# Plain attention: softmax normalisation batched over four heads, with reciprocals routed through DRAM and the multiply moved to GpSimd

A Trainium2 kernel in raw Bass, reviewed for correctness before it was run.

## The reference

~~~python
import numpy as np
import jax
import jax.numpy as jnp
def _softmax(x, axis=-1):
    return jax.nn.softmax(x, axis=axis)
def _gelu(x):
    return jax.nn.gelu(x, approximate=True)
def _silu(x):
    return jax.nn.silu(x)
def _sigmoid(x):
    return jax.nn.sigmoid(x)
def _layernorm(x, axis=-1, eps=1e-05):
    m = jnp.mean(x, axis=axis, keepdims=True)
    v = jnp.var(x, axis=axis, keepdims=True)
    return (x - m) / jnp.sqrt(v + eps)
def _scatter_add(tgt, idx, src, axis=0):
    return tgt.at[idx].add(src)
def _segment_sum(src, seg, n):
    return jax.ops.segment_sum(src, seg, n)
kernel_name = 'mk_seq_preln_d1_jaxref_r4_8e2243'
def setup_inputs(seed: int=0):
    np.random.seed(seed)
    _w = jnp.asarray
    def _L0_attn_setup():
        import jax, jax.numpy as jnp
        import numpy as np
        B, S, H, NH, MRP = (4, 256, 256, 16, 64)
        DK = H // NH
        VOCAB = 2 * MRP + 1
        def _rel_idx(seq_len):
            r = jnp.arange(seq_len)
            dist = r[None, :] - r[:, None]
            return jnp.clip(dist, -MRP, MRP) + MRP
        key = jax.random.key(seed)
        ks = jax.random.split(key, 12)
        sc = 1.0 / np.sqrt(H)
        inp = {'x': jax.random.normal(ks[0], (B, S, H), jnp.float32), 'mask': jnp.ones((B, S), jnp.int32), 'Wq': jax.random.normal(ks[1], (H, H), jnp.float32) * sc, 'bq': jnp.zeros((H,), jnp.float32), 'Wk': jax.random.normal(ks[2], (H, H), jnp.float32) * sc, 'bk': jnp.zeros((H,), jnp.float32), 'Wv': jax.random.normal(ks[3], (H, H), jnp.float32) * sc, 'bv': jnp.zeros((H,), jnp.float32), 'Wo': jax.random.normal(ks[4], (H, H), jnp.float32) * sc, 'bo': jnp.zeros((H,), jnp.float32), 'embK': jax.random.normal(ks[5], (VOCAB, DK), jnp.float32), 'embV': jax.random.normal(ks[6], (VOCAB, DK), jnp.float32)}
        return inp
    _L0_attn_in = _L0_attn_setup()
    def _L0_ffn_setup():
        import jax, jax.numpy as jnp
        import numpy as np
        D = 256
        H = 16
        DK = D // H
        E = 8
        DFF = 4 * D
        TOPK = 2
        EPS = 1e-05
        def _layernorm(x, g, b):
            m = jnp.mean(x, axis=-1, keepdims=True)
            v = jnp.mean(jnp.square(x - m), axis=-1, keepdims=True)
            return (x - m) * jax.lax.rsqrt(v + EPS) * g + b
        key = jax.random.key(seed)
        ks = jax.random.split(key, 16)
        s_in = 1.0 / np.sqrt(D)
        s_ff = 1.0 / np.sqrt(DFF)
        return {'x': jax.random.normal(ks[0], (2, 512, D), dtype=jnp.float32), 'ln1_g': jnp.ones((D,), jnp.float32), 'ln1_b': jnp.zeros((D,), jnp.float32), 'w_qkv': jax.random.normal(ks[1], (D, 3 * D), jnp.float32) * s_in, 'b_qkv': jnp.zeros((3 * D,), jnp.float32), 'w_o': jax.random.normal(ks[2], (D, D), jnp.float32) * s_in, 'b_o': jnp.zeros((D,), jnp.float32), 'ln2_g': jnp.ones((D,), jnp.float32), 'ln2_b': jnp.zeros((D,), jnp.float32), 'gate_w': jax.random.normal(ks[3], (D, E), jnp.float32) * s_in, 'gate_b': jnp.zeros((E,), jnp.float32), 'W1': jax.random.normal(ks[4], (E, D, DFF), jnp.float32) * s_in, 'b1': jnp.zeros((E, DFF), jnp.float32), 'W2': jax.random.normal(ks[5], (E, DFF, D), jnp.float32) * s_ff, 'b2': jnp.zeros((E, D), jnp.float32)}
    _L0_ffn_in = _L0_ffn_setup()
    _d = {'L0_attn_x': _L0_attn_in['x'], 'L0_attn_mask': _L0_attn_in['mask'], 'L0_attn_Wq': _L0_attn_in['Wq'], 'L0_attn_bq': _L0_attn_in['bq'], 'L0_attn_Wk': _L0_attn_in['Wk'], 'L0_attn_bk': _L0_attn_in['bk'], 'L0_attn_Wv': _L0_attn_in['Wv'], 'L0_attn_bv': _L0_attn_in['bv'], 'L0_attn_Wo': _L0_attn_in['Wo'], 'L0_attn_bo': _L0_attn_in['bo'], 'L0_attn_embK': _L0_attn_in['embK'], 'L0_attn_embV': _L0_attn_in['embV'], 'L0_ffn_ln1_g': _L0_ffn_in['ln1_g'], 'L0_ffn_ln1_b': _L0_ffn_in['ln1_b'], 'L0_ffn_w_qkv': _L0_ffn_in['w_qkv'], 'L0_ffn_b_qkv': _L0_ffn_in['b_qkv'], 'L0_ffn_w_o': _L0_ffn_in['w_o'], 'L0_ffn_b_o': _L0_ffn_in['b_o'], 'L0_ffn_ln2_g': _L0_ffn_in['ln2_g'], 'L0_ffn_ln2_b': _L0_ffn_in['ln2_b'], 'L0_ffn_gate_w': _L0_ffn_in['gate_w'], 'L0_ffn_gate_b': _L0_ffn_in['gate_b'], 'L0_ffn_W1': _L0_ffn_in['W1'], 'L0_ffn_b1': _L0_ffn_in['b1'], 'L0_ffn_W2': _L0_ffn_in['W2'], 'L0_ffn_b2': _L0_ffn_in['b2']}
    _x0 = _d['L0_attn_x']
    _d['L0_attn_x'] = jax.random.normal(jax.random.fold_in(jax.random.key(seed), 1), (2, 2048, 256), dtype=_x0.dtype)
    del _x0
    return _d
def reference(L0_attn_x, L0_attn_mask, L0_attn_Wq, L0_attn_bq, L0_attn_Wk, L0_attn_bk, L0_attn_Wv, L0_attn_bv, L0_attn_Wo, L0_attn_bo, L0_attn_embK, L0_attn_embV, L0_ffn_ln1_g, L0_ffn_ln1_b, L0_ffn_w_qkv, L0_ffn_b_qkv, L0_ffn_w_o, L0_ffn_b_o, L0_ffn_ln2_g, L0_ffn_ln2_b, L0_ffn_gate_w, L0_ffn_gate_b, L0_ffn_W1, L0_ffn_b1, L0_ffn_W2, L0_ffn_b2):
    def _L0_attn_ref(x, mask, Wq, bq, Wk, bk, Wv, bv, Wo, bo, embK, embV):
        import jax, jax.numpy as jnp
        import numpy as np
        B, S, H, NH, MRP = (4, 256, 256, 16, 64)
        DK = H // NH
        VOCAB = 2 * MRP + 1
        def _rel_idx(seq_len):
            r = jnp.arange(seq_len)
            dist = r[None, :] - r[:, None]
            return jnp.clip(dist, -MRP, MRP) + MRP
        nb, seq_len, _ = x.shape
        idx = _rel_idx(seq_len)
        rk = embK[idx]
        rv = embV[idx]
        def proj(W, b):
            return (x @ W.T + b).reshape(nb, seq_len, NH, DK).transpose(0, 2, 1, 3)
        q = proj(Wq, bq)
        k = proj(Wk, bk)
        v = proj(Wv, bv)
        logits = jnp.einsum('bhqd,bhkd->bhqk', q, k) + jnp.einsum('bhqd,qkd->bhqk', q, rk)
        w = jax.nn.softmax(logits, axis=-1)
        out = jnp.einsum('bhqk,bhkd->bhqd', w, v) + jnp.einsum('bhqk,qkd->bhqd', w, rv)
        out = out.transpose(0, 2, 1, 3).reshape(nb, seq_len, NH * DK)
        return out @ Wo.T + bo
    def _L0_ffn_ref(x, ln1_g, ln1_b, w_qkv, b_qkv, w_o, b_o, ln2_g, ln2_b, gate_w, gate_b, W1, b1, W2, b2):
        import jax, jax.numpy as jnp
        import numpy as np
        D = 256
        H = 16
        DK = D // H
        E = 8
        DFF = 4 * D
        TOPK = 2
        EPS = 1e-05
        def _layernorm(x, g, b):
            m = jnp.mean(x, axis=-1, keepdims=True)
            v = jnp.mean(jnp.square(x - m), axis=-1, keepdims=True)
            return (x - m) * jax.lax.rsqrt(v + EPS) * g + b
        B, S, _ = x.shape
        h = _layernorm(x, ln1_g, ln1_b)
        qkv = h @ w_qkv + b_qkv
        q, k, v = jnp.split(qkv, 3, axis=-1)
        q = q.reshape(B, S, H, DK)
        k = k.reshape(B, S, H, DK)
        v = v.reshape(B, S, H, DK)
        scores = jnp.einsum('bqhd,bkhd->bhqk', q, k) / np.sqrt(DK)
        attn = jax.nn.softmax(scores, axis=-1)
        o = jnp.einsum('bhqk,bkhd->bqhd', attn, v).reshape(B, S, D)
        x = x + o @ w_o + b_o
        h = _layernorm(x, ln2_g, ln2_b).reshape(B * S, D)
        logits = h @ gate_w + gate_b
        topv, topi = jax.lax.top_k(logits, TOPK)
        gw = jax.nn.softmax(topv, axis=-1)
        ew = jnp.sum(jax.nn.one_hot(topi, E, dtype=h.dtype) * gw[..., None], axis=1)
        hid = jax.nn.relu(jnp.einsum('td,edf->etf', h, W1) + b1[:, None, :])
        out_e = jnp.einsum('etf,efd->etd', hid, W2) + b2[:, None, :]
        moe = jnp.einsum('etd,te->td', out_e, ew)
        return x + moe.reshape(B, S, D)
    x = L0_attn_x
    x = x + _L0_attn_ref(_layernorm(x, axis=-1), L0_attn_mask, L0_attn_Wq, L0_attn_bq, L0_attn_Wk, L0_attn_bk, L0_attn_Wv, L0_attn_bv, L0_attn_Wo, L0_attn_bo, L0_attn_embK, L0_attn_embV)
    x = x + _L0_ffn_ref(_layernorm(x, axis=-1), L0_ffn_ln1_g, L0_ffn_ln1_b, L0_ffn_w_qkv, L0_ffn_b_qkv, L0_ffn_w_o, L0_ffn_b_o, L0_ffn_ln2_g, L0_ffn_ln2_b, L0_ffn_gate_w, L0_ffn_gate_b, L0_ffn_W1, L0_ffn_b1, L0_ffn_W2, L0_ffn_b2)
    return x
_drawn_inputs = setup_inputs
def setup_inputs(seed=0):
    import zlib
    import numpy as np
    out = dict(_drawn_inputs(seed))
    spreads = {'L0_attn_bq': (0.0, 0.1),
     'L0_attn_bk': (0.0, 0.8),
     'L0_attn_bv': (0.0, 0.1),
     'L0_attn_bo': (0.0, 0.1),
     'L0_ffn_ln1_g': (1.0, 0.2),
     'L0_ffn_ln1_b': (0.0, 0.1),
     'L0_ffn_b_qkv': (0.0, 0.1),
     'L0_ffn_b_o': (0.0, 0.1),
     'L0_ffn_ln2_g': (1.0, 0.2),
     'L0_ffn_ln2_b': (0.0, 0.1),
     'L0_ffn_gate_b': (0.0, 0.1),
     'L0_ffn_b1': (0.0, 0.371),
     'L0_ffn_b2': (0.0, 0.271)}
    factors = {}
    for name, (base, spread) in spreads.items():
        noise = np.random.default_rng([zlib.crc32(name.encode()), seed]).standard_normal(out[name].shape)
        drawn = base * np.exp(spread * noise) if base else spread * noise
        out[name] = jnp.asarray(drawn.astype(out[name].dtype))
    for name, factor in factors.items():
        out[name] = (out[name] * factor).astype(out[name].dtype)
    return out
~~~

## The kernel before

This version passed the check below.

Parts that the change does not touch are left out, as marked.

~~~python
import numpy as np
import concourse.bass as bass
import concourse.mybir as mybir
from contextlib import ExitStack
F32 = mybir.dt.float32
BF16 = mybir.dt.bfloat16
F32R = mybir.dt.float32r
ACT = mybir.ActivationFunctionType
ALU = mybir.AluOpType
AX = mybir.AxisListType
P = 128
D = 256
CH = D // P
NH = 16
DK = D // NH
NB = 2
S = 2048
T = NB * S
NT = S // P
MRP = 64
NE = 8
DFF = 4 * D
FC = DFF // P
G = 512
TPG = G // P
NG = T // G
EPS = 1e-5
Q_PART = (0, 0, 0, 1, 1, 2)
K_PART = (0, 1, 2, 0, 1, 0)
KR = len(Q_PART) * DK
NM = 3
# ... lines 32 to 35 left out
class Sem:
    def __init__(self, ctx, nc, name, credit):
        self.h = ctx.enter_context(nc.semaphore(name))
# ... lines 39 to 58 left out
def ident_and_ones(nc, ident):
    with ExitStack() as ctx:
        s_zero, s_ident = sems = [ctx.enter_context(nc.semaphore(n)) for n in ("s_zero", "s_ident")]
# ... lines 62 to 70 left out
def transposed_weight(nc, name, w_dram, out_sb, ident):
    with ExitStack() as ctx:
        raw = ctx.enter_context(nc.sbuf_tensor(name + "_raw", [P, CH, D], F32))
        ps = ctx.enter_context(nc.psum_tensor(name + "_ps", [P, CH, D], F32))
        s_load, s_tr, s_out = sems = [ctx.enter_context(nc.semaphore(name + n)) for n in ("_load", "_tr", "_out")]
# ... lines 76 to 92 left out
def ln_proj_stage(nc, mode, src, ident, weights, cols, v_bias, dram, gain=None, save_ln=None,
# ... lines 94 to 96 left out
    NPT, LAG = (2, 1) if halves else (3, 2)
    NS = 2 if two_ln else 1
    attn = mode != "gate"
    units = cols if attn else []
    NU = len(units)
    with ExitStack() as ctx:
        def sb(name, shape, dt=F32):
            return ctx.enter_context(nc.sbuf_tensor(f"{mode}_{name}", shape, dt))
        def ps(name, shape):
            return ctx.enter_context(nc.psum_tensor(f"{mode}_{name}", shape, F32))
# ... lines 107 to 203 left out
        LN_STEPS, VE_STEP = 7 * NS, 4
        PER = -(-LN_STEPS // (NU + LAG)) if NU else LN_STEPS
# ... lines 206 to 366 left out
U = 4
HEADS = NB * NH
NROT = 15
NZ = 2 * NROT + 1
W = 2 * P
def attention_stage(nc, rel, ident, sel, qd, kd, vd, o_rows, rel_tabs=None):
# ... lines 373 to 386 left out
    NR = len(ring)
    RPRO = 8 if rel else 0
    used = [k != "R" for k, _, _ in ring]
    use_no = [sum(used[:n]) for n in range(NR)]
    NUSE = sum(used)
    NP = 4
    place = {(k, c): n for n, (k, c, _) in enumerate(ring)}
    chunk_end = [place["W" if rel else "E", c] for c in range(4)]
    NSTEP = NR // 2
    EARLY = 64 * 5 // NSTEP
    def banks_until(step):
        return 64 * (step + 1) // NSTEP
    M_STEP = next(n for n in range(NSTEP) if banks_until(n) >= 64 - EARLY) + 1
    M_COPY = banks_until(M_STEP) - (64 - EARLY)
    A_AT = (1, 2, 2, 2, 8)
    FINALS = (2, 3, 4, 5)
# ... lines 403 to 408 left out
    with ExitStack() as ctx:
        def sb(name, shape, dt=F32):
            return ctx.enter_context(nc.sbuf_tensor(f"{tag}_{name}", shape, dt))
        def ps(name, shape):
            return ctx.enter_context(nc.psum_tensor(f"{tag}_{name}", shape, F32))
# ... lines 414 to 466 left out
        NLD = 2 * 6 if not rel else 18
# ... lines 468 to 511 left out
        def trip_r(sp, t, p, c, n):
# ... lines 513 to 515 left out
            for side in range(2):
                sp.dma_start(rows(dr_r, p % 2, side, 4 * c, 4), src[:, :, side, :]).then_inc(s_rw[c].h, 16)
            wait_all(sp, (s_rw[c], 32 * (t + 1)),
                     (s_amax, 64 * (t - 1) + 16 * (c + 1)))
            for side, i0, m, k0, k1 in window_pieces(c):
                sp.dma_start(delta[:, side, i0:i0 + m, k0:k1], skew(dr_r, p % 2, side, i0, m, k0, k1)
                             ).then_inc(s_dr[c].h, 16)
        def DR(c):
            return 16 * len(window_pieces(c))
# ... lines 525 to 535 left out
        def send_m(sp, t, p):
            s_mr.wait(sp, t + 1)
            sp.dma_start(qs[KR:KR + NM, p % U, :], mrow[:, :]).then_inc(s_mq.h, 16)
        def store_o(sp, t):
            b, h = head(t + HEADS - U)
            row, col = ready(sp, b * S), ready(sp, h * DK)
            s_nf.wait(sp, t + 1)
            sp.dma_start(o_rows[bass.ds(row, S), bass.ds(col, U * DK)].rearrange("(i q) c -> q i c", q=P),
                         ob[:, :, :]).then_inc(s_ob.h, 16)
        @blk.sync
        def _(sp):
            give_credits(sp, sems)
            for b in range(NB):
                if rel:
                    sp.dma_start(vall[:, b, 0:NROT, :], vd[b * S + 64:b * S + 64 + NROT * P, :].rearrange(
                        "(z p) c -> p z c", p=P)).then_inc(s_vall.h, 16)
                    sp.dma_start(vall[0:64, b, NROT, :], vd[(b + 1) * S - 64:(b + 1) * S, :]).then_inc(s_vall.h, 16)
                    sp.dma_start(vall[64:P, b, NROT, :], vd[b * S:b * S + 64, :]).then_inc(s_vall.h, 16)
                else:
                    sp.dma_start(vall[:, b, :, :], vd[b * S:(b + 1) * S, :].rearrange(
# ... lines 556 to 582 left out
            store_o(sp, HEADS)
            s_ob.wait(sp, 16 * (HEADS // U + 1))
            if rel:
                for c in range(4):
                    s_dr[c].wait(sp, DR(c) * (HEADS + 2))
                    s_pr[c].wait(sp, 32 * HEADS)
        NV = 5 if rel else 1
        NINIT = 9 if rel else 6
# ... lines 591 to 615 left out
        def _(pool):
            s_vall.wait(pool, 16 * NB * (3 if rel else 1))
            s_init.wait(pool, NINIT)
            lay_v(pool, 0, 0)
            with pool.Fori(0, HEADS // U) as it:
                for p in range(U):
                    lay_v(pool, U * it + p + 1, p + 1)
        def amax(dve, t, p, u):
# ... lines 624 to 629 left out
            if rel and k == 0:
                s_dr[i // 4].wait(dve, DR(i // 4) * (t + 1))
                if i % 4 == 0:
                    c = i // 4
# ... lines 634 to 644 left out
        def f_done(eng, t):
            s_fm.wait(eng, t + 1)
        def window_max(dve, t, p, i):
            s_sw.wait(dve, 2 * NT * t + 2 * i + 2)
            dve.reduce_max(pm[:, p % 2, i, 4:5], sw[:, p % 2, i, :], AX.X).then_inc(s_wm.h, 1)
        MS = 8
# ... lines 651 to 677 left out
        def add_rel_v(dve, t, p, c):
# ... lines 679 to 681 left out
            dve.tensor_tensor(out=dst, in0=psO[half, :], in1=dst, op=ALU.add).then_inc(s_fa.h, 1)
        def divide(dve, t, p, stores_before):
            col = (p - 1) % U * DK
            if col == 0:
                s_ob.wait(dve, 16 * stores_before)
            f_done(dve, t)
            s_nf.wait(dve, t)
            dve.reciprocal(rec[:, :], psF[:, :, DK]).then_inc(s_rec.h, 1)
            s_rec.wait(dve, t + 1)
            dve.tensor_tensor(out=ob[:, :, col:col + DK], in0=psF[:, :, 0:DK],
                              in1=rec[:, :].rearrange("p (i a) -> p i a", a=1).to_broadcast([P, NT, DK]),
                              op=ALU.mult).then_inc(s_nf.h, 1)
        @blk.vector
        def _(dve):
            dve.memset(vs[:, :, :, :], 0.0).then_inc(s_init.h, 1)
            s_init.wait(dve, 1)
            dve.memset(vs[:, :, :, DK:DK + 1], 1.0).then_inc(s_init.h, 1)
            dve.memset(zs[KR:KR + NM, :, :], 1.0).then_inc(s_init.h, 1)
            dve.memset(ot[:, :, :], 1.0).then_inc(s_init.h, 1)
            dve.memset(ob[:, :, :], 0.0).then_inc(s_init.h, 1)
            dve.memset(mp_all[:, NM * NT:P], 0.0).then_inc(s_init.h, 1)
            if rel:
                dve.memset(skp[:, :, :, :], 0.0).then_inc(s_init.h, 1)
                dve.memset(delta[:, 0, 0, 0:64], 0.0).then_inc(s_init.h, 1)
                dve.memset(delta[:, 1, NT - 1, 64:P], 0.0).then_inc(s_init.h, 1)
            s_init.wait(dve, NINIT)
            for u in range(64):
                amax(dve, 0, 0, u)
# ... lines 710 to 734 left out
            divide(dve, HEADS, 0, 0)
            s_nf.wait(dve, HEADS + 1)
        def copy_out(act, n, kind, release):
            s_fl.wait(act, n + 1)
# ... lines 739 to 742 left out
        def release_ring(eng, t, n):
# ... lines 744 to 748 left out
            if kind == "R":
                s_rw[c].wait(eng, 32 * (tt + 2 + 1))
            else:
                s_us.wait(eng, NUSE * tt + use_no[m] + 1)
# ... lines 753 to 756 left out
        def evacuate_o(act, t, p, c):
            s_us.wait(act, NUSE * t + use_no[chunk_end[c]] + 1)
            f_done(act, t - 1)
            act.activation(ot[:, p % 2, c * G:(c + 1) * G], psO[:, :], ACT.Copy).then_inc(s_oev.h, 1)
        @blk.scalar
        def _(act):
            s_init.wait(act, NINIT)
            if rel:
                for n in range(RPRO):
                    copy_out(act, n, "R", lambda: n >= NP and s_rw[n % 4].wait(act, 32 * (n // 4)))
                for c in range(4):
                    s_rw[c].wait(act, 64)
            for n in range(2):
                copy_out(act, At(0, n), ring[n][0], lambda: None)
# ... lines 771 to 784 left out
        def a_unit(pe, t, p, u):
# ... lines 786 to 792 left out
            pe.matmul(psA[:, u % 2, :], qs[0:KR, p % U, i * P:(i + 1) * P], zs[0:KR, p % U, z0:z0 + G],
                      start=True, stop=True).then_inc(s_a.h, 1)
        class Head:
            def __init__(self, it, k):
                self.it, self.value = it, U * it + k
        def m_transpose(pe, tv):
            s_m.wait(pe, MS * (tv + 1))
            s_nf.wait(pe, tv)
            pe.transpose(psF[:, 0:4, :].rearrange("p a b -> p (a b)"), mp_all[:, :], ident[:, :]
                         ).then_inc(s_mt.h, 1)
# ... lines 803 to 882 left out
        def finals(pe, t, p, c):
# ... lines 884 to 891 left out
            if c == 3:
                last.then_inc(s_fm.h, 1)
        @blk.tensor
        def _(pe):
            s_init.wait(pe, NINIT)
            if rel:
                for n in range(RPRO):
# ... lines 899 to 939 left out
                    use(pe, At(HEADS, n), *ring[n], HEADS, 0)
            for c in range(4):
                finals(pe, HEADS, 0, c)
PR = 3 * DK
NP2 = 2
Q2 = (0, 0, 1)
K2 = (0, 1, 0)
AHEAD = 12
LEAD = 8
EVAC = 21
STEPS = 16
BANKS = 64
TURNS = 34
F_STEP, M_STEP = 2, 11
ORDER = "assaOsaas"
def body_turns():
    out, halves = [], 0
    for k in range(STEPS):
        for item in ORDER:
            if item == "O" and k in (F_STEP, M_STEP):
                out.append(("F" if k == F_STEP else "M", None))
            elif item == "a":
                if halves % 2 == 0:
                    out.append(("A", AHEAD + halves // 2))
                halves += 1
    assert len(out) == TURNS and halves == 64
    return out
def plain_attention(nc, ident, sel, qd, kd, vd, ot_rows):
    body = body_turns()
    units = [n for n, (kind, _) in enumerate(body) if kind == "A"]
    first = [("A", a) for a in range(32)] + [("M", None)] + [("A", 32 + a) for a in range(AHEAD)]
    PT = len(first)
    A0, NA = 32 + AHEAD, 32
    NPR = 16
    with ExitStack() as ctx:
        def sb(name, shape, dt=F32):
            return ctx.enter_context(nc.sbuf_tensor(f"pa_{name}", shape, dt))
        def ps(name, shape):
            return ctx.enter_context(nc.psum_tensor(f"pa_{name}", shape, F32))
        sems = []
        def sem(name, credit=256):
            sems.append(Sem(ctx, nc, f"pa_{name}", credit))
            return sems[-1]
        qs = sb("qs", [P, U, S], F32R)
        zs = sb("zs", [P, U, S], F32R)
        vall = sb("vall", [P, NB, NT, D])
        vs = sb("vs", [P, 2, NT, 32])
        pr = sb("p", [P, NPR, G])
        ot = sb("ot", [P, 2, S])
        selD = sb("selD", [P, 32])
        pm = sb("pm", [P, 2, BANKS])
        nm = sb("nm", [P, NT])
        mrow = sb("mrow", [NT, NP2, P], F32R)
        rec = sb("rec", [P, G])
        ob = sb("ob", [P, 2, G])
        psA = [ps(f"psA{n}", [P, 2, G]) for n in range(2)]
        psS = ps("psS", [P, 3, G])
        psO = ps("psO", [P, G])
        s_one, s_init, s_vall, s_v = sem("s_one"), sem("s_init"), sem("s_vall"), sem("s_v")
        s_qz = [sem(f"s_qz{i}") for i in range(U)]
        s_a, s_am, s_nm, s_mt, s_mh, s_mr, s_mq = (sem(n) for n in
            ("s_a", "s_am", "s_nm", "s_mt", "s_mh", "s_mr", "s_mq"))
        s_fl, s_ex, s_us, s_oev = (sem(n) for n in ("s_fl", "s_ex", "s_us", "s_oev"))
        s_fm, s_rec, s_nf = (sem(n) for n in ("s_fm", "s_rec", "s_nf"))
        s_ob = [sem(f"s_ob{i}") for i in range(2)]
        ctx.callback(clear_semaphores, nc, sems)
        blk = ctx.enter_context(nc.Block())
        NLD = 4 * len(Q2)
        NINIT = 4
        lead = 3
        def head(t):
            n = t % HEADS
            return n // NH, n % NH
        def a_no(t, n):
            return A0 + NA * t + sum(m < n for m in units)
        def slot(i):
            return 1 if i % BANKS == BANKS - 1 else i % BANKS % 3
        def before(i):
            return max(j for j in range(i - 4, i) if slot(j) == slot(i))
        def released(engine, t, n):
# ... lines 1020 to 1024 left out
            elif kind == "F":
                s_nf.wait(engine, t + 1)
            else:
                s_mr.wait(engine, t + 2)
        @blk.sync
        def _(sp):
            def load_stacks(t, p):
# ... lines 1032 to 1035 left out
                for half in range(2):
                    for parts, dst, src in ((Q2, qs, qd), (K2, zs, kd)):
                        for i, part in enumerate(parts):
                            at = 64 * half + i * DK
                            sp.dma_start(dst[at:at + DK, slot, :].bitcast(F32),
                                         src[part, bass.ds(row, DK), bass.ds(col, S)]).then_inc(s_qz[slot].h, 16)
            def send_m(t, p):
                s_mr.wait(sp, t + 1)
                for m in range(NP2):
                    at = 64 + PR + m
                    sp.dma_start(qs[at:at + 1, p % U, :].bitcast(F32), mrow[:, m, :].bitcast(F32)
                                 ).then_inc(s_mq.h, 16)
            def store_o(t, p):
                b, h = head(t + HEADS - 1)
                row, col = ready(sp, h * DK), ready(sp, b * S)
                s_nf.wait(sp, t + 1)
                for c in range(4):
                    sp.dma_start(ot_rows[bass.ds(row, DK), bass.ds(col + c * G, G)],
                                 ob[32 * c:32 * c + DK, p % 2, :]).then_inc(s_ob[p % 2].h, 16)
            give_credits(sp, sems)
            for t in range(lead):
                s_one.wait(sp, t + 1)
                load_stacks(t, t)
                if t == 0:
                    for b in range(NB):
                        sp.dma_start(vall[:, b, :, :], vd[b * S:(b + 1) * S, :].rearrange("(z p) c -> p z c", p=P)
                                     ).then_inc(s_vall.h, 16)
            s_one.wait(sp, U)
            send_m(0, 0)
            with sp.Fori(0, HEADS // U) as it:
                for p in range(U):
                    t = U * it + p
                    load_stacks(t + lead, p + lead)
                    store_o(t, p)
                    send_m(t + 1, p + 1)
            for t in range(HEADS, HEADS + lead):
                s_qz[t % U].wait(sp, 16 * NLD * (t // U + 1))
            s_mq.wait(sp, 16 * NP2 * (HEADS + 1))
            store_o(HEADS, 0)
            s_ob[0].wait(sp, 64 * (HEADS // 2 + 1))
            s_ob[1].wait(sp, 64 * (HEADS // 2))
        @blk.gpsimd
        def _(pool):
            def lay_v(t, p):
                b, h = head(t)
                b, col = ready(pool, b), ready(pool, h * DK)
                s_us.wait(pool, STEPS * (t - 1))
                pool.tensor_copy(vs[:, p % 2, :, 0:DK], vall[:, bass.ds(b, 1), :, bass.ds(col, DK)].rearrange(
                    "p b z d -> p (b z) d")).then_inc(s_v.h, 1)
            s_vall.wait(pool, 16 * NB)
            s_init.wait(pool, NINIT)
            lay_v(0, 0)
            with pool.Fori(0, HEADS // U) as it:
                for p in range(U):
                    lay_v(U * it + p + 1, p + 1)
        @blk.vector
        def _(dve):
            def reduce_turn(a, w, number, p):
                s_a.wait(dve, number + 1)
                par, a = (p + a // 32) % 2, a % 32
                dve.reduce_max(pm[:, par, 2 * a:2 * a + 2], psA[w][:, :, :], AX.X).then_inc(s_am.h, 1)
                if a == 31:
                    s_am.wait(dve, number + 1)
                    dve.tensor_reduce(nm[:, :], pm[:, par, :].rearrange("p (i k) -> p i k", k=4), AX.X, ALU.max,
                                      negate=True).then_inc(s_nm.h, 1)
            def split_m(t, w):
                s_mt.wait(dve, t + 1)
                s_mq.wait(dve, 16 * NP2 * t)
                src = psA[w][0:NT, 0, 0:P]
                dve.tensor_copy(mrow[:, 0, :], src).then_inc(s_mh.h, 1)
                s_mh.wait(dve, t + 1)
                dve.tensor_tensor(out=mrow[:, 1, :], in0=src, in1=mrow[:, 0, :], op=ALU.subtract).then_inc(s_mr.h, 1)
            def divide(t, p, w, stores_before):
                s_fm.wait(dve, t + 1)
                dve.reciprocal(rec[:, :], psA[w][:, 1, :]).then_inc(s_rec.h, 1)
                s_rec.wait(dve, t + 1)
                s_ob[p % 2].wait(dve, 64 * stores_before)
                dve.tensor_tensor(out=ob[:, p % 2, :], in0=psA[w][:, 0, :], in1=rec[:, :], op=ALU.mult
                                  ).then_inc(s_nf.h, 1)
            for k in range(U):
                dve.memset(zs[96:128, k, :].bitcast(F32), 1.0).then_inc(s_one.h, 1)
            dve.memset(vs[:, :, :, :], 0.0).then_inc(s_init.h, 1)
            s_init.wait(dve, 1)
            dve.memset(vs[:, :, :, DK:DK + 1], 1.0).then_inc(s_init.h, 1)
            dve.memset(ot[:, :, :], 1.0).then_inc(s_init.h, 1)
            dve.tensor_copy(selD[:, :], sel[:, DK:DK + 1].to_broadcast([P, 32])).then_inc(s_init.h, 1)
            s_init.wait(dve, NINIT)
            for n, (kind, a) in enumerate(first):
                if kind == "A":
                    reduce_turn(a, n % 2, a, 0)
                else:
                    split_m(0, n % 2)
            with dve.Fori(0, HEADS // U) as it:
                for p in range(U):
                    t = U * it + p
                    for n, (kind, a) in enumerate(body):
                        w = (PT + n) % 2
                        if kind == "A":
                            reduce_turn(a, w, a_no(t, n), p + 1)
                        elif kind == "M":
                            split_m(t + 1, w)
                        else:
                            divide(t, p, w, 2 * it + p // 2)
            divide(HEADS, 0, PT % 2, HEADS // 2)
            s_nf.wait(dve, HEADS + 1)
        @blk.scalar
        def _(act):
            def exp(t, i):
                s_fl.wait(act, BANKS * t + i + 1)
                s_us.wait(act, STEPS * t + (i - NPR) // 4 + 1)
                act.activation(pr[:, i % NPR, :], psS[:, slot(i), :], ACT.Exp).then_inc(s_ex.h, 1)
            def evacuate(t, p, c):
                s_us.wait(act, STEPS * t + 4 * c + 4)
                s_nf.wait(act, t)
                act.activation(ot[:, p % 2, c * G:(c + 1) * G], psO[:, :], ACT.Copy).then_inc(s_oev.h, 1)
            s_init.wait(act, NINIT)
            for i in range(EVAC - 16):
                exp(0, i)
# ... lines 1154 to 1161 left out
        def _(pe):
# ... lines 1163 to 1167 left out
                last = pe.matmul(psA[w][:, half, :], qs[0:PR, k % U, i * P:(i + 1) * P],
                                 zs[0:PR, k % U, e * G:(e + 1) * G], start=True, stop=True)
                if half:
                    last.then_inc(s_a.h, 1)
            def turn_m(t, w):
                s_nm.wait(pe, t + 1)
                pe.transpose(psA[w][0:NT, 0, 0:P], nm[:, :], ident[:, :]).then_inc(s_mt.h, 1)
            def gather_heads(t, p, w):
                s_oev.wait(pe, 4 * t)
                for x, pick in enumerate((sel, selD)):
                    for c in range(4):
                        last = pe.matmul(psA[w][32 * c:32 * c + 32, x, :], pick[:, :],
                                         ot[:, (p - 1) % 2, c * G:(c + 1) * G],
                                         start=True, stop=True, tile_position=(0, 32 * c))
                last.then_inc(s_fm.h, 1)
            def fill(t, p, i):
                s_ex.wait(pe, BANKS * t + before(i) + 1)
                if i == 0:
                    s_mq.wait(pe, 16 * NP2 * (t + 1))
                c, z = i // 16, i % 16
                at = 64
                pe.matmul(psS[:, slot(i), :], zs[at:at + PR + NP2, p % U, z * P:(z + 1) * P],
                          qs[at:at + PR + NP2, p % U, c * G:(c + 1) * G], start=True, stop=True).then_inc(s_fl.h, 1)
            def weigh(t, p, k):
                s_ex.wait(pe, BANKS * t + 4 * k + 4)
# ... lines 1193 to 1200 left out
                last.then_inc(s_us.h, 1)
            s_init.wait(pe, NINIT)
            for n, (kind, a) in enumerate(first):
                if n >= 2:
# ... lines 1205 to 1242 left out
def selection(nc, ident, sel):
    with ExitStack() as ctx:
        s_sel, = sems = [ctx.enter_context(nc.semaphore(n)) for n in ("s_sel",)]
# ... lines 1246 to 1248 left out
        def _(dve):
            dve.reduce_sum(sel[:, :], ident[:, :].rearrange("p (j c) -> p c j", c=32), AX.X).then_inc(s_sel, 1)
            dve.wait_ge(s_sel, 1)
def rel_tables(nc, ident, emb_k, emb_v, e_stack, ev, ev_side, k_side, zero):
    with ExitStack() as ctx:
        def sb(name, shape, dt=F32):
            return ctx.enter_context(nc.sbuf_tensor("rt_" + name, shape, dt))
        ek_rows = sb("ek_rows", [P, P])
        ekt = sb("ekt", [DK, P])
        psE = ctx.enter_context(nc.psum_tensor("rt_psE", [P, P], F32))
# ... lines 1259 to 1262 left out
        s_ld, s_ek, s_z, s_e, s_st = sems = [ctx.enter_context(nc.semaphore("rt_" + n)) for n in
# ... lines 1264 to 1283 left out
        def _(dve):
# ... lines 1285 to 1287 left out
            n = [0]
            def then(ins, wait=True):
                n[0] += 1
                ins.then_inc(s_e, 1)
# ... lines 1292 to 1310 left out
def load_small(nc, name, pairs, adds=()):
    with ExitStack() as ctx:
        s_ld, s_add = sems = [ctx.enter_context(nc.semaphore(n)) for n in (name + "_ld", name + "_add")]
# ... lines 1314 to 1328 left out
def out_stage(nc, tag, o_rows, wo, bo, resid, dst, ident):
    with ExitStack() as ctx:
        def sb(name, shape, dt=F32):
            return ctx.enter_context(nc.sbuf_tensor(f"{tag}_{name}", shape, dt))
# ... lines 1333 to 1341 left out
        psT = ctx.enter_context(nc.psum_tensor(f"{tag}_psT", [P, CH, G], F32))
        psY = ctx.enter_context(nc.psum_tensor(f"{tag}_psY", [P, 2, 2, D], F32))
# ... lines 1344 to 1396 left out
        def _(act):
            with act.Fori(0, NG // 2) as it:
                for q in range(2):
                    g = 2 * it + q
                    for c in range(CH):
                        s_t.wait(act, CH * g + c + 1)
                        if c == 0:
                            s_y.wait(act, 2 * (g - 1))
                        act.activation(ot[:, q, c, :], psT[:, c, :], ACT.Copy).then_inc(s_ot.h, 1)
                    s_yo.wait(act, 2 * (g + 1))
                    act.dma_start(dv[bass.ds(g, 1), :, :, :].rearrange("g p j c -> p (g j) c"), y[:, q, :, :]
# ... lines 1408 to 1421 left out
BT = 384
BJ = BT // P
NBLK = (2 * T - NE) // BT + NE
MOST = -(-T // BT)
NPAY = 4
RG = T + BT
XW = 272
EW0, ID0 = D, D + NE
NROWS = NE * RG + BT
U32, I32 = mybir.dt.uint32, mybir.dt.int32
PARTS = ((0, 0), (0, 1), (1, 0))
def route_stage(nc, A, ot_rows, f_rows, acc, xs, wo, bo, ident, gate, gain, gb, b1_t, onehot, tab):
    TT = T // P
    with ExitStack() as ctx:
        def sb(name, shape, dt=F32):
            return ctx.enter_context(nc.sbuf_tensor("ro_" + name, shape, dt))
        def ps(name, shape):
            return ctx.enter_context(nc.psum_tensor("ro_" + name, shape, F32))
        sems = []
        def sem(name):
            sems.append(ctx.enter_context(nc.semaphore("ro_" + name)))
# ... lines 1443 to 1496 left out
        def _(sp):
            sp.dma_start(b1r[:, :], A["ffn_b1"].rearrange("e (f p) -> (e f) p", p=P)).then_inc(s_b, 16)
            for g in range(NG):
                q = g % 2
                if g >= 2:
                    sp.wait_ge(s_yo, 2 * (g - 1))
                sp.dma_start(ot[:, q, :, :], ov[g]).then_inc(s_ot[q], 16)
                sp.dma_start(res[:, q, :, :], rv[g]).then_inc(s_ld[q], 16)
                if g == 1:
# ... lines 1506 to 1552 left out
        def _(pe):
# ... lines 1554 to 1605 left out
            pe.wait_ge(s_c, 5)
            pe.wait_ge(s_init, 2)
            for g in range(NG):
                if g + 1 < NG:
# ... lines 1610 to 1633 left out
        def _(dve):
            n = [0]
            def then(ins, wait=True):
                n[0] += 1
                ins.then_inc(s_v, 1)
                if wait:
                    dve.wait_ge(s_v, n[0])
            def constants():
# ... lines 1642 to 1651 left out
                dve.memset(pay[:, :, :, ID0 + 1:XW], 0.0).then_inc(s_pad, 1)
                dve.memset(hot5[:, :, TPG, :], 0.0).then_inc(s_init, 1)
                dve.wait_ge(s_cv, 2)
                then(dve.tensor_scalar(base0[:, :], number[:, :], float(RG), None, ALU.mult))
                dve.tensor_copy(base[:, 0, :], base0[:, :]).then_inc(s_init, 1)
                then(dve.tensor_tensor(out=mask[:, :, :],
                                       in0=number[:, :].rearrange("p (e a) -> p e a", a=1).to_broadcast([P, NE, NE]),
                                       in1=number[:, :].rearrange("p (a e) -> p a e", a=1).to_broadcast([P, NE, NE]),
                                       op=ALU.is_ge), wait=False)
                dve.wait_ge(s_init, 2)
                dve.wait_ge(s_bt, 1)
                dve.tensor_copy(b1_t[:, :, :], psL[:, 0:NE * FC].rearrange("p (e f) -> p f e", f=FC)).then_inc(s_b1, 1)
            def residual(g):
# ... lines 1665 to 1676 left out
                for o, a, b, op in ((0, 1, 4, ALU.add), (1, 1, 4, ALU.subtract), (2, 2, 5, ALU.add)):
                    then(dve.tensor_tensor(out=m[:, o, :], in0=st[:, :, a], in1=st[:, :, b], op=op), wait=o == 2)
                then(dve.tensor_scalar(mean[:, q, :], m[:, 0, :], 0.5, None, ALU.mult), wait=False)
                then(dve.scalar_tensor_tensor(out=m[:, 3, :], in0=m[:, 1, :], scalar=0.25, in1=m[:, 1, :],
                                              op0=ALU.mult, op1=ALU.mult))
# ... lines 1682 to 1684 left out
            def normalise(g):
# ... lines 1686 to 1691 left out
                for j in range(TPG):
                    dve.tensor_scalar(pay[:, z, j, 0:D], f2[:, q, j, :], mean[:, q, j:j + 1], rs[:, q, j:j + 1],
                                      ALU.subtract, ALU.mult).then_inc(s_h, 1)
                then(dve.tensor_copy(pay[:, z, :, ID0:ID0 + 1],
                                     idi[:, g * TPG:(g + 1) * TPG].rearrange("p (j a) -> p j a", a=1)), wait=False)
# ... lines 1697 to 1730 left out
            def places(g):
# ... lines 1732 to 1740 left out
                for k in range(2):
                    then(dve.tensor_tensor(out=prod[:, q, :, k, :], in0=hot[:, q, :, k, :], in1=rk[:, q, :, :],
                                           op=ALU.mult), wait=k == 1)
                then(dve.reduce_sum(posf[:, q, :, :], prod[:, q, :, :, :], AX.X))
                if g >= NPAY:
# ... lines 1746 to 1748 left out
            def table():
# ... lines 1750 to 1774 left out
                then(dve.scalar_tensor_tensor(out=rowt[:, :, :], in0=rowt[:, :, :], scalar=-float(NE * RG),
                                              in1=onehot[:, :, :], op0=ALU.add, op1=ALU.mult), wait=False)
                then(dve.tensor_tensor(out=ext[:, :, :], in0=onehot[:, :, :], in1=by_expert(number[:, :]), op=ALU.mult))
                then(dve.reduce_sum(tabf[:, 1, :], rowt[:, :, :], AX.X), wait=False)
# ... lines 1779 to 1796 left out
def expert_stage(nc, A, xs, acc, out, ident, gain, b1_t, onehot, tab):
    NU = NBLK * FC
    NHID = 4
    with ExitStack() as ctx:
        def sb(name, shape, dt=F32):
            return ctx.enter_context(nc.sbuf_tensor("mo_" + name, shape, dt))
        sems = []
        def sem(name):
            sems.append(ctx.enter_context(nc.semaphore("mo_" + name)))
# ... lines 1806 to 1819 left out
        psT = ctx.enter_context(nc.psum_tensor("mo_psT", [P, CH, G], F32))
        psH = ctx.enter_context(nc.psum_tensor("mo_psH", [P, 3, G], F32))
        psY = ctx.enter_context(nc.psum_tensor("mo_psY", [P, BJ, G], F32))
# ... lines 1823 to 1834 left out
        def _(sp):
            for b in range(NBLK):
# ... lines 1837 to 1851 left out
                if b >= 3:
                    sp.wait_ge(s_yb, BJ * (b - 2))
                sp.dma_start(b2[:, b % 3, :], A["ffn_b2"][bass.ds(ex, 1), :].to_broadcast([P, D])).then_inc(s_b2[b % 3], 16)
            for q in range(2):
                sp.wait_ge(s_sc[q], 16 * BJ * ((NBLK + 1 - q) // 2))
# ... lines 1857 to 1959 left out
        def _(dve):
# ... lines 1961 to 1988 left out
            def split_h(b):
# ... lines 1990 to 1995 left out
                dve.tensor_tensor(out=hp[:, q, 1, :, :], in0=hb[:, q, :, :], in1=hp[:, q, 0, :, :], op=ALU.subtract
                                  ).then_inc(s_hs, 1)
            def pick(b):
                q = b % 2
                dve.wait_ge(s_x[b % 3], 16 * (b // 3 + 1))
# ... lines 2001 to 2005 left out
                dve.tensor_tensor(out=wsel[:, q, :, :], in0=xb[:, b % 3, :, EW0:EW0 + NE],
                                  in1=one.to_broadcast([P, BJ, NE]), op=ALU.mult).then_inc(s_pick, 1)
                dve.tensor_tensor(out=b1sel[:, q, :, :], in0=b1_t[:, :, :], in1=one.to_broadcast([P, FC, NE]),
                                  op=ALU.mult).then_inc(s_pick, 1)
                dve.tensor_copy(ids[:, q, :], xb[:, b % 3, :, ID0]).then_inc(s_pick, 1)
                dve.wait_ge(s_pick, 4 * b + 2)
# ... lines 2012 to 2014 left out
            def finish(b):
# ... lines 2016 to 2021 left out
                for j in range(BJ):
                    dve.scalar_tensor_tensor(out=y[:, q, j, :], in0=psY[:, j, 0:D], scalar=wt[:, q, j:j + 1],
                                             in1=yb[:, q, j, :], op0=ALU.mult, op1=ALU.add).then_inc(s_y, 1)
            pick(0)
            split_h(0)
# ... lines 2027 to 2055 left out
                        low_w2(b + 1, 1)
            finish(NBLK - 1)
def program(nc, A, out):
    def dram(name, shape, dt=F32):
        return nc.dram_tensor(name, shape, dt).ap()
    q_parts, kl_parts, kr_parts = (dram(n, (3, D, T), BF16) for n in ("q_parts", "kl_parts", "kr_parts"))
    q2, k2 = (dram(n, (NP2, D, T)) for n in ("q_halves", "k_halves"))
    v_rows, o_rows, f_rows = (dram(n, (T, D)) for n in ("v_rows", "o_rows", "f_rows"))
    ot_rows = dram("ot_rows", (D, T))
    acc = dram("acc_rows", (T + BT, D))
    x1 = acc[0:T, :]
    xs = dram("sorted_rows", (NROWS, XW))
    tables = dram("skewed_tables", (NG, NT, P, W))
    dr_r, dr_p = (tables[4 * n:4 * n + 4].rearrange("(a b) i q r -> a b i q r", a=2) for n in range(2))
    def column(vec, c):
        return vec[c * P:(c + 1) * P].rearrange("(p a) -> p a", a=1)
    with ExitStack() as top:
        def sb(stack, name, shape, dt=F32):
            return stack.enter_context(nc.sbuf_tensor(name, shape, dt))
# ... lines 2075 to 2108 left out
        with ExitStack() as two:
# ... lines 2110 to 2113 left out
                vb = sb(st, "v_bias2", [P, D])
                load_small(nc, "l2", [(wt[:, :, :], A["ffn_w_qkv"].rearrange("(c p) n -> p c n", p=P)),
                                      (vb[:, :], bcast_rows(A["ffn_b_qkv"][2 * D:3 * D]))]
                           + [(cols[:, c:c + 1], column(A["ffn_b_qkv"], c)) for c in range(2 * CH)]
                           + [(gain[:, k, c:c + 1], column(A[n], c)) for c in range(CH)
                              for k, n in enumerate(("ffn_ln1_g", "ffn_ln1_b"))])
                units = [(c * P, cols[:, c:c + 1], float(DK) ** -0.5, (q2, c * P)) for c in range(CH)]
                units += [(D + c * P, cols[:, 2 + c:3 + c], 1.0, (k2, c * P)) for c in range(CH)]
                ln_proj_stage(nc, "plain", x1, ident, wt, units, vb, {"v": v_rows}, gain=gain, save_ln=f_rows)
            plain_attention(nc, ident, sel, q2, k2, v_rows, ot_rows)
        with ExitStack() as three:
            b1_t = sb(three, "b1_t", [P, FC, NE])
            onehot = sb(three, "onehot", [P, NBLK, NE])
            tab = sb(three, "block_table", [P, 2 * NBLK + NE], I32)
            gain = sb(three, "gain2", [P, 2, CH])
            with ExitStack() as st:
                wo = sb(st, "wo2", [P, CH, D])
                bo = sb(st, "bo2", [P, D])
                gate = sb(st, "gate", [P, CH, NE])
# ... lines 2133 to 2141 left out
def kernel(**inputs):
# ... lines 2143 to 2148 left out
    for name, value in inputs.items():
# ... lines 2150 to 2156 left out
        args[short] = nc.dram_tensor(short, a.shape, _mybir.dt.from_np(a.dtype), kind="ExternalInput").ap()
    out = nc.dram_tensor("out", (T, D), _mybir.dt.float32, kind="ExternalOutput").ap()
# ... lines 2159 to 2162 left out
~~~

## The change

Each head used to take a reciprocal over a 128x512 tile of replicated denominators, then a multiply, both on VectorE. The new version copies the gathered head once into a four-head buffer `ob`, sends the four denominator rows through DRAM into a dense [128, 64] tile, and inverts that once per four heads. The reciprocals are broadcast back into `recb`, and GpSimd does one multiply into `done`, which is then stored. The second set of gather matmuls disappears, and evacuation of the output bank moves one exp later.

~~~diff
--- before.py
+++ after.py
@@ -945,9 +945,10 @@
 Q2 = (0, 0, 1)
 K2 = (0, 1, 0)
 AHEAD = 12
 LEAD = 8
-EVAC = 21
+EVAC = 22
+RC_TURN = 14
 STEPS = 16
 BANKS = 64
 TURNS = 34
 F_STEP, M_STEP = 2, 11
@@ -963,9 +964,9 @@
                     out.append(("A", AHEAD + halves // 2))
                 halves += 1
     assert len(out) == TURNS and halves == 64
     return out
-def plain_attention(nc, ident, sel, qd, kd, vd, ot_rows):
+def plain_attention(nc, ident, sel, qd, kd, vd, den_d, rec_d, ot_rows):
     body = body_turns()
     units = [n for n, (kind, _) in enumerate(body) if kind == "A"]
     first = [("A", a) for a in range(32)] + [("M", None)] + [("A", 32 + a) for a in range(AHEAD)]
     PT = len(first)
@@ -985,28 +986,31 @@
         vall = sb("vall", [P, NB, NT, D])
         vs = sb("vs", [P, 2, NT, 32])
         pr = sb("p", [P, NPR, G])
         ot = sb("ot", [P, 2, S])
-        selD = sb("selD", [P, 32])
         pm = sb("pm", [P, 2, BANKS])
         nm = sb("nm", [P, NT])
         mrow = sb("mrow", [NT, NP2, P], F32R)
-        rec = sb("rec", [P, G])
-        ob = sb("ob", [P, 2, G])
+        den = sb("den", [P, U * S // P])
+        rec = sb("rec", [P, U * S // P])
+        recb = sb("recb", [P, U, G])
+        ob = sb("ob", [P, U, G])
+        done = sb("done", [P, U, G])
         psA = [ps(f"psA{n}", [P, 2, G]) for n in range(2)]
         psS = ps("psS", [P, 3, G])
         psO = ps("psO", [P, G])
         s_one, s_init, s_vall, s_v = sem("s_one"), sem("s_init"), sem("s_vall"), sem("s_v")
         s_qz = [sem(f"s_qz{i}") for i in range(U)]
         s_a, s_am, s_nm, s_mt, s_mh, s_mr, s_mq = (sem(n) for n in
             ("s_a", "s_am", "s_nm", "s_mt", "s_mh", "s_mr", "s_mq"))
         s_fl, s_ex, s_us, s_oev = (sem(n) for n in ("s_fl", "s_ex", "s_us", "s_oev"))
-        s_fm, s_rec, s_nf = (sem(n) for n in ("s_fm", "s_rec", "s_nf"))
-        s_ob = [sem(f"s_ob{i}") for i in range(2)]
+        s_fm, s_nf = sem("s_fm"), sem("s_nf")
+        s_dw, s_dr, s_rec, s_rw, s_rr, s_ml, s_ob = (sem(n) for n in
+            ("s_dw", "s_dr", "s_rec", "s_rw", "s_rr", "s_ml", "s_ob"))
         ctx.callback(clear_semaphores, nc, sems)
         blk = ctx.enter_context(nc.Block())
         NLD = 4 * len(Q2)
-        NINIT = 4
+        NINIT = 5
         lead = 3
         def head(t):
             n = t % HEADS
             return n // NH, n % NH
@@ -1044,15 +1048,30 @@
                 for m in range(NP2):
                     at = 64 + PR + m
                     sp.dma_start(qs[at:at + 1, p % U, :].bitcast(F32), mrow[:, m, :].bitcast(F32)
                                  ).then_inc(s_mq.h, 16)
-            def store_o(t, p):
-                b, h = head(t + HEADS - 1)
-                row, col = ready(sp, h * DK), ready(sp, b * S)
+            def spread_reciprocals(t, n):
                 s_nf.wait(sp, t + 1)
                 for c in range(4):
-                    sp.dma_start(ot_rows[bass.ds(row, DK), bass.ds(col + c * G, G)],
-                                 ob[32 * c:32 * c + DK, p % 2, :]).then_inc(s_ob[p % 2].h, 16)
+                    row = 32 * c + DK
+                    sp.dma_start(den_d[:, c * G:(c + 1) * G].rearrange("(a u) q -> a u q", a=1),
+                                 ob[row:row + 1, :, :]).then_inc(s_dw.h, 16)
+                s_dw.wait(sp, 64 * (n + 1))
+                sp.dma_start(den[:, :], den_d.rearrange("u (x j) -> (u x) j", j=U * S // P)).then_inc(s_dr.h, 16)
+                s_rec.wait(sp, n + 1)
+                sp.dma_start(rec_d.rearrange("u (x j) -> (u x) j", j=U * S // P), rec[:, :]).then_inc(s_rw.h, 16)
+                s_rw.wait(sp, 16 * (n + 1))
+                for c in range(4):
+                    sp.dma_start(recb[32 * c:32 * c + DK, :, :],
+                                 bass.AP(rec_d.tensor, rec_d.offset + c * G, [[0, DK], [S, U], [1, G]])
+                                 ).then_inc(s_rr.h, 16)
+            def store_o(t, n):
+                b, h = head(t + HEADS - U)
+                row, col = ready(sp, h * DK), ready(sp, b * S)
+                s_ml.wait(sp, n + 1)
+                for c in range(4):
+                    sp.dma_start(ot_rows[bass.ds(row, U * DK), bass.ds(col + c * G, G)].rearrange(
+                        "(u d) q -> d u q", u=U), done[32 * c:32 * c + DK, :, :]).then_inc(s_ob.h, 16)
             give_credits(sp, sems)
             for t in range(lead):
                 s_one.wait(sp, t + 1)
                 load_stacks(t, t)
@@ -1065,16 +1084,19 @@
             with sp.Fori(0, HEADS // U) as it:
                 for p in range(U):
                     t = U * it + p
                     load_stacks(t + lead, p + lead)
-                    store_o(t, p)
+                    if p == 0:
+                        spread_reciprocals(t, it)
                     send_m(t + 1, p + 1)
+                    if p == 0:
+                        store_o(t, it)
             for t in range(HEADS, HEADS + lead):
                 s_qz[t % U].wait(sp, 16 * NLD * (t // U + 1))
             s_mq.wait(sp, 16 * NP2 * (HEADS + 1))
-            store_o(HEADS, 0)
-            s_ob[0].wait(sp, 64 * (HEADS // 2 + 1))
-            s_ob[1].wait(sp, 64 * (HEADS // 2))
+            spread_reciprocals(HEADS, HEADS // U)
+            store_o(HEADS, HEADS // U)
+            s_ob.wait(sp, 64 * (HEADS // U + 1))
         @blk.gpsimd
         def _(pool):
             def lay_v(t, p):
                 b, h = head(t)
@@ -1087,8 +1109,13 @@
             lay_v(0, 0)
             with pool.Fori(0, HEADS // U) as it:
                 for p in range(U):
                     lay_v(U * it + p + 1, p + 1)
+                    if p == 0:
+                        s_rr.wait(pool, 64 * (it + 1))
+                        s_ob.wait(pool, 64 * it)
+                        pool.tensor_tensor(out=done[:, :, :], in0=ob[:, :, :], in1=recb[:, :, :], op=ALU.mult
+                                           ).then_inc(s_ml.h, 1)
         @blk.vector
         def _(dve):
             def reduce_turn(a, w, number, p):
                 s_a.wait(dve, number + 1)
@@ -1104,22 +1131,22 @@
                 src = psA[w][0:NT, 0, 0:P]
                 dve.tensor_copy(mrow[:, 0, :], src).then_inc(s_mh.h, 1)
                 s_mh.wait(dve, t + 1)
                 dve.tensor_tensor(out=mrow[:, 1, :], in0=src, in1=mrow[:, 0, :], op=ALU.subtract).then_inc(s_mr.h, 1)
-            def divide(t, p, w, stores_before):
+            def keep_head(t, p, w):
                 s_fm.wait(dve, t + 1)
-                dve.reciprocal(rec[:, :], psA[w][:, 1, :]).then_inc(s_rec.h, 1)
-                s_rec.wait(dve, t + 1)
-                s_ob[p % 2].wait(dve, 64 * stores_before)
-                dve.tensor_tensor(out=ob[:, p % 2, :], in0=psA[w][:, 0, :], in1=rec[:, :], op=ALU.mult
-                                  ).then_inc(s_nf.h, 1)
+                dve.tensor_copy(ob[:, (p - 1) % U, :], psA[w][:, 0, :]).then_inc(s_nf.h, 1)
+            def invert(n):
+                s_dr.wait(dve, 16 * (n + 1))
+                dve.reciprocal(rec[:, :], den[:, :]).then_inc(s_rec.h, 1)
             for k in range(U):
                 dve.memset(zs[96:128, k, :].bitcast(F32), 1.0).then_inc(s_one.h, 1)
             dve.memset(vs[:, :, :, :], 0.0).then_inc(s_init.h, 1)
             s_init.wait(dve, 1)
             dve.memset(vs[:, :, :, DK:DK + 1], 1.0).then_inc(s_init.h, 1)
             dve.memset(ot[:, :, :], 1.0).then_inc(s_init.h, 1)
-            dve.tensor_copy(selD[:, :], sel[:, DK:DK + 1].to_broadcast([P, 32])).then_inc(s_init.h, 1)
+            dve.memset(ob[:, :, :], 1.0).then_inc(s_init.h, 1)
+            dve.memset(recb[:, :, :], 1.0).then_inc(s_init.h, 1)
             s_init.wait(dve, NINIT)
             for n, (kind, a) in enumerate(first):
                 if kind == "A":
                     reduce_turn(a, n % 2, a, 0)
@@ -1134,11 +1161,19 @@
                             reduce_turn(a, w, a_no(t, n), p + 1)
                         elif kind == "M":
                             split_m(t + 1, w)
                         else:
-                            divide(t, p, w, 2 * it + p // 2)
-            divide(HEADS, 0, PT % 2, HEADS // 2)
-            s_nf.wait(dve, HEADS + 1)
+                            if p == 1:
+                                s_ml.wait(dve, it + 1)
+                            keep_head(t, p, w)
+                        if p == 0 and n == RC_TURN:
+                            invert(it)
+            keep_head(HEADS, 0, PT % 2)
+            invert(HEADS // U)
+            s_rr.wait(dve, 64 * (HEADS // U + 1))
+            s_ob.wait(dve, 64 * (HEADS // U))
+            dve.tensor_tensor(out=done[:, :, :], in0=ob[:, :, :], in1=recb[:, :, :], op=ALU.mult
+                              ).then_inc(s_ml.h, 1)
         @blk.scalar
         def _(act):
             def exp(t, i):
                 s_fl.wait(act, BANKS * t + i + 1)
@@ -1173,13 +1208,11 @@
                 s_nm.wait(pe, t + 1)
                 pe.transpose(psA[w][0:NT, 0, 0:P], nm[:, :], ident[:, :]).then_inc(s_mt.h, 1)
             def gather_heads(t, p, w):
                 s_oev.wait(pe, 4 * t)
-                for x, pick in enumerate((sel, selD)):
-                    for c in range(4):
-                        last = pe.matmul(psA[w][32 * c:32 * c + 32, x, :], pick[:, :],
-                                         ot[:, (p - 1) % 2, c * G:(c + 1) * G],
-                                         start=True, stop=True, tile_position=(0, 32 * c))
+                for c in range(4):
+                    last = pe.matmul(psA[w][32 * c:32 * c + 32, 0, :], sel[:, :], ot[:, (p - 1) % 2, c * G:(c + 1) * G],
+                                     start=True, stop=True, tile_position=(0, 32 * c))
                 last.then_inc(s_fm.h, 1)
             def fill(t, p, i):
                 s_ex.wait(pe, BANKS * t + before(i) + 1)
                 if i == 0:
@@ -2061,8 +2094,9 @@
     q_parts, kl_parts, kr_parts = (dram(n, (3, D, T), BF16) for n in ("q_parts", "kl_parts", "kr_parts"))
     q2, k2 = (dram(n, (NP2, D, T)) for n in ("q_halves", "k_halves"))
     v_rows, o_rows, f_rows = (dram(n, (T, D)) for n in ("v_rows", "o_rows", "f_rows"))
     ot_rows = dram("ot_rows", (D, T))
+    den_d, rec_d = dram("denominators", (U, S)), dram("reciprocals", (U, S))
     acc = dram("acc_rows", (T + BT, D))
     x1 = acc[0:T, :]
     xs = dram("sorted_rows", (NROWS, XW))
     tables = dram("skewed_tables", (NG, NT, P, W))
@@ -2119,9 +2153,9 @@
                               for k, n in enumerate(("ffn_ln1_g", "ffn_ln1_b"))])
                 units = [(c * P, cols[:, c:c + 1], float(DK) ** -0.5, (q2, c * P)) for c in range(CH)]
                 units += [(D + c * P, cols[:, 2 + c:3 + c], 1.0, (k2, c * P)) for c in range(CH)]
                 ln_proj_stage(nc, "plain", x1, ident, wt, units, vb, {"v": v_rows}, gain=gain, save_ln=f_rows)
-            plain_attention(nc, ident, sel, q2, k2, v_rows, ot_rows)
+            plain_attention(nc, ident, sel, q2, k2, v_rows, den_d, rec_d, ot_rows)
         with ExitStack() as three:
             b1_t = sb(three, "b1_t", [P, FC, NE])
             onehot = sb(three, "onehot", [P, NBLK, NE])
             tab = sb(three, "block_table", [P, 2 * NBLK + NE], I32)
~~~

## The check

The check is the build for the chip, then a run in the instruction-level simulator with its race detector on. The run must end, and the outputs must be finite and agree with the reference within bounds. The ways it can end:

A. it passes
B. a data race: two accesses to the same memory (SBUF, PSUM or DRAM) that nothing orders, a PSUM bank conflict among them
C. a semaphore race: a wait that different increments can meet, or an increment or clear that is not ordered with a wait and can change what the wait sees
D. deadlock or hang: instructions wait on each other for ever, whether the build finds the cycle, the simulator stops, or the run times out
E. NaN or inf turns up in an output or on the way
F. wrong values: finite, but they differ from the reference by more than the check allows
G. a read of memory that was never written or still holds another tile's data, or an access out of bounds
H. the build refuses the kernel: no space, an operand or instruction that the hardware rules do not allow, or a check of the builder such as low-precision accumulation
I. the chip stops the program with an error

## The review, before the run

**Deadlock (SP, DVE, GpSimd).** `body_turns` puts F at turn 5 and M at turn 24, so `RC_TURN = 14` lies between them.
- In a p = 0 trip SP runs `load_stacks`, `spread_reciprocals`, `send_m(t+1)`, then `store_o`.
- The spread needs `s_nf` t+1 (turn 5), its own DMAs, and the reciprocal at turn 14.
- `send_m(t+1)` needs turn 24, and the first fill that needs its rows is bank 64, at step 14. Nothing SP waits for comes after something that needs SP.
- GpSimd waits on `s_rr` only after `lay_v(t+1)`, so PE has its V for the next head.
- The p = 1 wait `s_ml.wait(dve, it + 1)` needs work that was all released in the p = 0 trip.
- The waits inside `load_stacks` are not shown. The slot it refills held head t-1, whose fills end in trip t-1, so that wait should clear before turn 14.

**EVAC 22.** By the visible prologue (`EVAC - 16` exps), evacuation of chunk c now follows exp 16c+21.
- That exp needs fill 16c+21, which by `ORDER` and `LEAD = 8` precedes weigh 4c+3.
- It also needs `s_us` 4c+2, that is weigh 4c+1.
- Fill 16c+25 needs exp 16c+22, after the evacuation, but the evacuation needs weigh 4c+3, already issued.
- At the head's end, exp(t+1, 5) needs fill 69, issued in step 15 before the weigh. There is no cycle. The ACT and PE loop bodies are hidden, so this is inferred.

**`ob`.** `keep_head` writes slot (p-1)%4, so after p = 0 the buffer holds heads t-4..t-1, matching `head(t + HEADS - U)`. Slots 0–2 are rewritten after the p = 1 wait on `s_ml`, and slot 3 later still. The denominator DMAs finished earlier in the same chain (`s_dw`, `s_dr`, `s_rec`, `s_rw`, `s_rr`, `s_ml`).

**`den`, `rec`, `den_d`, `rec_d`, `recb`.** SP waits `s_rec` n+1 and `s_rw` before going on, and waits `s_ml` n+1 in `store_o`. Trip n+1 therefore starts with every reader of trip n finished. With `s_dw`, this covers the DRAM write-then-read pairs, which queue order alone would not.

**`done`.** GpSimd waits `s_ob` 64*it before rewriting it. The last write is by DVE after `s_ob` 512 and `s_rr` 576. DVE's read of its own `ob` write is ordered through SP's `s_nf` wait.

**Counts.**
- `s_init` has five increments (two on `vs`, then `ot`, `ob`, `recb`) and `NINIT = 5`.
- `s_dw`, `s_rr` and `s_ob` take 4x16 per group over nine groups, and every wait is at a full multiple of 64. No later group's DMA can be in flight at a wait.
- `s_ml` gets eight increments from GpSimd and one from DVE. The ninth comes after `s_ob` 512, hence after SP's wait for eight.

**Layout.**
- U*S/P = 64, so `(u x)` is 4*32 = 128 partitions.
- Row 32c+16 of the gather is `sel` column DK, the same sum `selD` replicated.
- `recb[32c+d, u, q]` reads `rec_d[u, c*G+q]`, which matches `ob`.
- The store view `(u d) q -> d u q` is [16, 4, 512] on both sides. h is a multiple of 4, so 64 rows stay within D.

**Uninitialised or bad values.** `ob` and `recb` start at 1.0. The first group inverts 1.0 and 4.0, and its result lands in heads 28–31, which the last store overwrites after the first is known complete. The four gather matmuls write all 128 partitions of psA bank 0, and bank 1 is no longer read in an F turn.

**PSUM.** The F release is still `s_nf` t+1, now signalled by the copy that reads the bank.

**Build.** SBUF comes to about 174 KiB per partition, under the roughly 208 KiB the Trainium skill's SBUF page gives. GpSimd touches only SBUF. The DRAM source repeats through a zero step, which a source may do.

**Numerics.** The fp32 reciprocal and multiply are unchanged in kind.

The place that deserves the least trust is the later evacuation against the hidden PE order, together with the hidden wait in `load_stacks`.

A 86%, B 4%, C 2%, D 4%, E 0.5%, F 1.5%, G 0.5%, H 1.3%, I 0.2%

Forecast: A

## The result

The version passed the check. It also gave the right result on a Trainium2 chip.

## Which parts matter

Each of these was run through the same check:

- the change without its part at lines 1074 to 1091 (from `store_o(HEADS, 0)`) of the kernel before: was refused by the build ("AssertionError: assertion failed: bass.cur_block.is_none() /   line 2188, in kernel: program(nc, args, out) /   line 2152, in program: plain_attention(nc, ident, sel, q2, k2, v_rows, den_d, rec_d, ot_rows)")

## Why

The version passed the check and gave the right result on a Trainium2 chip, so nothing in those runs contradicts the orderings below. The slips named are worked out from the code and were not run.

**Turn for the reciprocal.** F is turn 5 of `body_turns` and M is turn 24. In a p = 0 trip, VectorE's code order is `keep_head` (turn 5), `invert(it)` (turn 14), `split_m` (turn 24). SP's order is `spread_reciprocals`, `send_m`, `store_o`.
- SP's `s_nf.wait(sp, t + 1)` is met by turn 5. VectorE's wait on `s_dr` at turn 14 is met by DMAs that SP issues after that. SP's `s_rec` wait is met by turn 14.
- With `RC_TURN` below 5, VectorE would wait on `s_dr` before the copy that SP needs before it can load `den`: a deadlock.
- With `RC_TURN` near the last turns, SP could not reach `send_m` in time. By `LEAD = 8`, bank 64 should be due at step 14 and needs those rows in `fill`, so later A turns could stall. The PE loop that would settle the exact limit is left out.

**Reuse of `ob`.** After the p = 0 copy the buffer holds heads t-4 to t-1. The p = 1 copy into slot 0 comes after `s_ml.wait(dve, it + 1)`. The later copies follow it in VectorE's order. The multiply behind `s_ml` waits on `s_rr`, and SP issues those loads only after its `s_dw` wait on the denominator stores, so the DMA readers are finished too. Without that wait, the copy would race the multiply. Placed at p = 0 before `keep_head`, it would deadlock, because SP needs that copy to start the chain.

**DRAM round trips.** `s_dw.wait(sp, 64 * (n + 1))` stands between writing `den_d` and reading it, and `s_rw.wait(sp, 16 * (n + 1))` does so for `rec_d`. Both are full counts. Queue order alone would not do: the Trainium skill's page "DMA: Bandwidth & Descriptors" says DMAs on one queue are not ordered write to read. SP waits on `s_ml` in `store_o` before the next group, so `den`, `rec` and `recb` are free by then.

**Initial values.** The broadcast fills only partitions 32c to 32c+15 of `recb`, yet the multiply reads all 128. `dve.memset(recb[:, :, :], 1.0)` covers the rest. The first group reads slots 0 to 2 of `ob` before any head is there, and its memset covers them. With either one missing, the multiply would read bytes that nothing in this stage had written. The first group's result lands in heads 28 to 31. The last store rewrites them, and it follows `s_ob` 512 through VectorE's wait and `s_ml`.

**Counts.** Five initial increments meet `NINIT = 5`. `s_dw`, `s_rr` and `s_ob` each take 64 per group over nine groups, 576 in all. `s_ml` takes eight increments from GpSimd and one from VectorE.

**Evacuation.** With `EVAC = 22`, the exp after an evacuation is, by the visible prologue, 16c+22, which fill 16c+25 needs. The evacuation itself needs weigh 4c+3. The pass shows this order works; the hidden loops prevent a full proof from the text.

**The run with a part left out.** Without lines 1074 to 1091, the build refused with "assertion failed: bass.cur_block.is_none()". The old tail then still says `s_ob[0].wait`, while `s_ob` is now one `Sem`. The likely reading is an exception inside the block, with the assertion raised while contexts unwind; the message does not name the statement. This shows that the part cannot be dropped alone. It says nothing about ordering or values.

## On a chip

The real timing of DMA completions and of the engines is what a simulator pass leaves open, though its race detector looks for unordered accesses and PSUM bank conflicts; the DMA and PSUM skill pages describe stale reads and bank collisions on silicon. For this version the chip run gave the right result, and the changed code waits for full counts before each dependent DMA.

## The review in hindsight

The forecast was right. The step that decided it was placing F at turn 5, `RC_TURN` at 14 and M at turn 24, then following SP's order through `spread_reciprocals`, `send_m` and `store_o`: "Nothing SP waits for comes after something that needs SP." As worded that is too broad: VectorE's `invert` needs SP's load of `den`, and both `s_rec` and M come after that wait. What holds is that SP issues that load earlier in its own order. The reuse argument for `ob` and the chain of waits that frees `den`, `rec` and `recb` also stand.

One real gap is small. The review says "`ob` and `recb` start at 1.0" but explains only the first group. It does not note that partitions 32c+16 to 32c+31 of `recb` are never loaded in any group, so its memset is needed for the whole loop. The two doubts it kept, the hidden PE order and the hidden wait in `load_stacks`, were fairly marked as inferred.

## What to carry to other kernels

When per-item work is batched and given a round trip through DRAM, write down each engine's code order and check that every link of the chain is released by an instruction that the releasing engine reaches without first waiting on a later link. Then find the wait that stops the producer from refilling the batch buffer. Check that each dependent DMA waits for the earlier one's full semaphore count, since sharing a queue does not order a write before a read. Where an operation reads more partitions or slots than are loaded, look for the memset that covers the rest.
